# A change to a kernel

A Trainium2 kernel in raw Bass. Each change is traced through the code before it is run; then its result is given, and at the end why.

## The inputs

The reference program's inputs, by name, type and shape:

~~~text
x: float32 [2, 2048, 512]
ctx_1024: float32 [2, 128, 512]
mask_BxS2_ik0: int32 [2, 128]
g_xattn: float32 [1]
g_ffn: float32 [1]
L0_xattn_w_q: float32 [512, 512]
L0_xattn_w_kv: float32 [512, 1024]
L0_xattn_w_proj: float32 [512, 512]
L0_xattn_b_proj: float32 [512]
L0_xattn_g_x: float32 [512]
L0_xattn_b_x: float32 [512]
L0_xattn_g_kv: float32 [512]
L0_xattn_b_kv: float32 [512]
L0_ffn_ln_gamma: float32 [512]
L0_ffn_ln_beta: float32 [512]
L0_ffn_fc1_q: int32 [512, 2048]
L0_ffn_fc1_scales: float32 [4, 2048]
L0_ffn_fc1_bias: float32 [2048]
L0_ffn_fc2_q: int32 [2048, 512]
L0_ffn_fc2_scales: float32 [16, 512]
L0_ffn_fc2_bias: float32 [512]
~~~

## The kernel

This version passes the check below. Parts that the changes do not touch are left out, as marked.

~~~python
from contextlib import ExitStack
import numpy as np
import concourse.bass as bass
from concourse import mybir
F32 = mybir.dt.float32
F32R = mybir.dt.float32r
F16 = mybir.dt.float16
BF16 = mybir.dt.bfloat16
I32 = mybir.dt.int32
ALU = mybir.AluOpType
ACT = mybir.ActivationFunctionType
AX = mybir.AxisListType
P = 128
# ... lines 14 to 21 left out
def build(nc, x, ctx, mask, g_xattn, g_ffn, w_q, w_kv, w_proj, b_proj, g_x, b_x, g_kv, b_kv,
          ln_gamma, ln_beta, fc1_q, fc1_scales, fc1_bias, fc2_q, fc2_scales, fc2_bias, out):
    B, S, D = x.shape
    KEYS = ctx.shape[1]
    F = fc1_q.shape[1]
    KB = D // P
    FB = F // P
    TT = CHUNK // P
    NCHUNK = B * S // CHUNK
    SCALE = HEAD ** -0.5
# ... lines 32 to 35 left out
    x1_dram = nc.dram_tensor("x1_dram", (B, S, D), F32, kind="Internal").ap()
# ... lines 37 to 42 left out
    with ExitStack() as whole:
# ... lines 44 to 55 left out
        b2_rows = sb("b2_rows", [P, D], F32)
        x_in, x_norm = sb("x_in", [P, TT, D], F32), sb("x_norm", [P, TT, D], F32)
# ... lines 58 to 63 left out
        GROUP = 4
# ... lines 65 to 67 left out
        with ExitStack() as raw:
            s1_raw, q1_raw, s2_raw, q2_raw = (
                raw.enter_context(nc.sbuf_tensor(name, shape, dt)) for name, shape, dt in (
                    ("s1_raw", [P, FB // GROUP, KB, GROUP * P], F32), ("q1_raw", [P, FB // GROUP, KB, GROUP * P], I32),
                    ("s2_raw", [P, FB, D], F32), ("q2_raw", [P, FB, D], I32)))
# ... lines 73 to 76 left out
        with ExitStack() as attn:
            def ab(name, shape, dt):
                return sb(name, shape, dt, attn)
            wq_hi = ab("wq_hi", [P, KB, D], F32R)
            wp_hi, wp_lo = ab("wp_hi", [P, KB, D], F32R), ab("wp_lo", [P, KB, D], F32R)
            v_parts = [ab(f"v{n}", [P, B, D], BF16) for n in range(3)]
            minus_row = ab("minus_row", [P, HG, KEYS], F32R)
            wq_lo = ab("wq_lo", [P, KB, D], F32R)
            k_hi, k_lo = (ab(n, [P, B, KB, HG, KEYS], F32R) for n in ("k_hi", "k_lo"))
            fill_col = ab("fill_col", [P, B], F32)
            ones16 = ab("ones16", [P, HEAD], BF16)
            bp_rows = ab("bp_rows", [P, D], F32)
            max_row = [ab(f"max_row{n}", [P, CHUNK], F32R) for n in range(2)]
            attention(nc, locals())
        feed_forward(nc, locals())
def split_product(nc, out, stationary, moving, blocks=None):
    n = len(stationary)
    for k in blocks or range(n):
        (s_hi, s_lo), (m_hi, m_lo) = stationary[k], moving[k]
        nc.tensor.matmul(out, s_hi, m_hi, start=(k == 0), stop=False)
        nc.tensor.matmul(out, s_hi, m_lo, start=False, stop=False)
        last = nc.tensor.matmul(out, s_lo, m_hi, start=False, stop=(k == n - 1))
    return last
def attention(nc, env):
    g = env.get
    eps, pause, pool_pause, x1_stored = g("eps"), g("pause"), g("pool_pause"), g("x1_stored")
    (wq_hi, wq_lo, wp_hi, wp_lo, k_hi, k_lo, v_parts, fill_col, minus_row, ones16, bp_rows, max_row, ident, expo,
     gx_c, bx_c, gkv_c, bkv_c, x_chunks, x_tiles, x1_tiles, ctx, mask, cols, gates, half_gate, b2_rows) = (g(n) for n in (
         "wq_hi", "wq_lo", "wp_hi", "wp_lo", "k_hi", "k_lo", "v_parts", "fill_col", "minus_row", "ones16", "bp_rows",
         "max_row", "ident", "expo", "gx_c", "bx_c", "gkv_c", "bkv_c", "x_chunks", "x_tiles", "x1_tiles", "ctx", "mask",
         "cols", "gates", "half_gate", "b2_rows"))
    B, D, KB, FB, TT, KEYS, NCHUNK, SCALE = (g(n) for n in ("B", "D", "KB", "FB", "TT", "KEYS", "NCHUNK", "SCALE"))
    (x_in, x_norm, xt_f, xt_hi, xt_lo, stats, mean_var, ln_a, ln_r1, ln_b, ln_c, ln_r2, ln_s2, ln_r, u_scale, lng_c, lnb_c,
     x1_chunks) = (g(n) for n in ("x_in", "x_norm", "xt_f", "xt_hi", "xt_lo", "stats", "mean_var", "ln_a", "ln_r1", "ln_b",
                                  "ln_c", "ln_r2", "ln_s2", "ln_r", "u_scale", "lng_c", "lnb_c", "x1_chunks"))
    vectors = [g(n) for n in ("g_x", "b_x", "g_kv", "b_kv", "ln_gamma", "ln_beta", "fc1_bias")]
    NV = 6 * KB + FB
    UNITS = NCHUNK * KB
# ... lines 115 to 121 stand in the diff
        def sem(name):
            return scope.enter_context(nc.semaphore(name))
        q_f = [sb(f"q_f{n}", [P, CHUNK], F32) for n in range(2)]
        q_hi = [sb(f"q_hi{n}", [P, CHUNK], F32R) for n in range(4)]
        q_lo = [sb(f"q_lo{n}", [P, CHUNK], F32R) for n in range(4)]
        maxima = [sb(f"maxima{n}", [P, TT, HG], F32) for n in range(2)]
        with ExitStack() as early:
            def tmp(name, shape, dt):
                return early.enter_context(nc.sbuf_tensor(name, shape, dt))
            vec_rows = tmp("vec_rows", [NV, P], F32)
            ctx_sb = tmp("ctx_sb", [P, B, D], F32)
            ctx_t = tmp("ctx_t", [P, KB, B * KEYS], F32)
            mask_rows = tmp("mask_rows", [P, B * KEYS], I32)
            mask_col = tmp("mask_col", [P, B], I32)
            wkv = tmp("wkv", [P, KB, 2 * D], F32)
            wq_raw, wp_raw = tmp("wq_raw", [P, KB, D], F32), tmp("wp_raw", [P, KB, D], F32)
            valid, masked = tmp("valid", [P, B * KEYS], F32), tmp("masked", [P, B * KEYS], F32)
            n_valid, some_valid, divisor, inv_divisor, fill_a, var_eps, ctx_r = (
                tmp(n, [P, B], F32) for n in ("n_valid", "some_valid", "divisor", "inv_divisor", "fill_a",
                                              "c_var_eps", "c_rstd"))
            k_sum, k_mean = tmp("k_sum", [P, KB, B], F32), tmp("k_mean", [P, KB, B], F32)
            v_rest = tmp("v_rest", [P, B, D], F32)
            minus_f = tmp("minus_f", [P, HG, KEYS], F32)
            ctx_bn, ctx_mv = tmp("c_stats", [P, B, 6], F32), tmp("c_mean_var", [P, B, 2], F32)
            k_full = tmp("k_full", [P, KB, B * KEYS], F32)
        p_f = [sb(f"p_f{n}", [P, CHUNK], F32) for n in range(HG)]
        p_hi = [sb(f"p_hi{n}", [P, CHUNK], F16) for n in range(HG)]
        p_lo = [sb(f"p_lo{n}", [P, CHUNK], F16) for n in range(HG)]
        inv_den = sb("inv_den", [P, CHUNK], F32)
        o_f = [sb(f"o_f{n}", [P, CHUNK], F32) for n in range(2)]
        o_hi = [sb(f"o_hi{n}", [P, KB, CHUNK], F32R) for n in range(2)]
        o_lo = [sb(f"o_lo{n}", [P, KB, CHUNK], F32R) for n in range(2)]
        x_res = [sb(f"x_res{n}", [P, D], F32) for n in range(2)]
        x1_out = [sb(f"x1_out{n}", [P, D], F32) for n in range(2)]
        def psum(name):
            return scope.enter_context(nc.psum_tensor(name, [P, 512], F32))
        ps_max = [psum("ps_max0"), psum("ps_max1")]
        ps_s = [psum("ps_s0"), psum("ps_s1")]
        ps_o, ps_den = psum("ps_o"), psum("ps_den")
        ps_qm = psum("ps_qm")
        ps_xp = psum("ps_xp")
        ps_ctx, ps_cols = ps_max, ps_o
        ps_k, ps_v = [ps_s[0], ps_s[1], ps_den, ps_max[0]], [ps_o, ps_den]
        (vec_loaded, ctx_loaded, mask_loaded, gate_loaded, wkv_loaded, wq_loaded, wp_loaded, bias_loaded, ident_ready,
         pool_step, dve_step, vec_t, cols_ready, tanh_ready, ctx_stats, ctx_rstd, ctx_normed, ctx_turned, ctx_t_ready,
         k_done, k_taken, k_zeroed, v_done, wq_hi_ready, wq_lo_ready, wp_hi_ready, wp_lo_ready, bias_scaled,
         fill_ready, k_hi_ready, k_lo_ready, v_first, v_rest_ready, v_second, v_ready, wp_scaled, minus_ready, setup_over) = (sem(n) for n in (
             "vec_loaded", "ctx_loaded", "mask_loaded", "gate_loaded", "wkv_loaded", "wq_loaded", "wp_loaded",
             "bias_loaded", "ident_ready", "pool_step", "dve_step", "vec_t", "cols_ready", "tanh_ready", "ctx_stats",
             "ctx_rstd", "ctx_normed", "ctx_turned", "ctx_t_ready", "k_done", "k_taken", "k_zeroed", "v_done",
             "wq_hi_ready", "wq_lo_ready", "wp_hi_ready", "wp_lo_ready", "bias_scaled", "fill_ready", "k_hi_ready",
             "k_lo_ready", "v_first", "v_rest_ready", "v_second", "v_ready", "wp_scaled", "minus_ready", "setup_over"))
        x_loaded = sem("x_loaded")
        res_loaded = [sem("res_loaded0"), sem("res_loaded1")]
        (stats_some, stats_ready, ln_step, rstd_ready, norm_ready, xt_turned, xt_f_ready, xt_hi_ready, xt_lo_ready,
         q_done, q_f_ready, q_hi_ready, q_lo_ready, max_done, max_taken, max_turned, max_row_ready, s_done,
         p_f_ready, p_hi_ready, p_lo_dve, p_lo_pool, pv_done, den_inv, o_f_ready, o_hi_ready, o_lo_ready,
         proj_done, x1_ready, res_biased) = (sem(n) for n in (
             "stats_some", "stats_ready", "ln_step", "rstd_ready", "norm_ready", "xt_turned", "xt_f_ready",
             "xt_hi_ready", "xt_lo_ready", "q_done", "q_f_ready", "q_hi_ready", "q_lo_ready", "max_done",
             "max_taken", "max_turned", "max_row_ready", "s_done", "p_f_ready", "p_hi_ready", "p_lo_dve",
             "p_lo_pool", "pv_done", "den_inv", "o_f_ready", "o_hi_ready", "o_lo_ready", "proj_done", "x1_ready",
             "res_biased"))
        def real(i, k, n):
            return not isinstance(i, int) or 0 <= PER * i + k < n
        def every_step(eng, step, setup):
            for k in range(FIRST, PER):
                if k in setup:
                    setup[k]()
                step(0, k)
            with eng.Fori(1, LOOPS - 1) as i:
                for k in range(PER):
                    step(i, k)
            for k in range(LAST - PER * (LOOPS - 1)):
                step(LOOPS - 1, k)
        def load_vectors(eng, which):
            for n in which:
                v, at = vectors[n], n * KB
                eng.dma_start(vec_rows[at:at + v.shape[0] // P, :], v.rearrange("(n p) -> n p", p=P)).then_inc(vec_loaded, 16)
        def proj_bank(i, k):
            return ps_qm if not real(i, k + KB, UNITS) and k % 2 else ps_xp
        block = scope.enter_context(nc.Block())
        @block.sync
        def _(sp):
            def load_x(i, c):
                if real(i, KB * c, UNITS + KB):
                    n = 2 * i + c
                    source = x_chunks[c % 2, i + c // 2, :, :, :] if real(i, KB * c, UNITS) else x1_chunks[0, 0, :, :, :]
                    if not real(i, KB * c, UNITS):
                        for stored in x1_stored:
                            sp.wait_ge(stored, 16 * TT // 2)
                    sp.lower_val(source.offset * 4)
                    after(sp, norm_ready, TT * n)
                    sp.dma_start(x_in[:, :, :], source).then_inc(x_loaded, 16)
            def step(i, k):
                if isinstance(i, int) and PER * i + k == UNITS - 2:
                    sp.wait_ge(q_done, UNITS)
                    g("load_w1")(sp, 0)
                if k % KB == 0:
                    load_x(i, k // KB + 2)
                tile = k - 4
                if real(i, tile, UNITS):
                    c, t = tile // KB, tile % KB
                    source = x_tiles[c % 2, i + c // 2, t, :, :]
                    sp.lower_val(source.offset * 4)
                    after(sp, x1_ready, PER * i + tile - 1)
                    sp.dma_start(x_res[t % 2][:, :], source).then_inc(res_loaded[t % 2], 16)
                tile = k - 5
                if real(i, tile, UNITS):
                    c, t = tile // KB, tile % KB
                    target = x1_tiles[c % 2, i + c // 2, t, :, :]
                    sp.lower_val(target.offset * 4)
                    after(sp, x1_ready, PER * i + tile + 1)
                    sp.dma_start(target, x1_out[t % 2][:, :]).then_inc(x1_stored[t % 2], 16)
            def load_context():
# ... lines 237 to 244 stand in the diff
            every_step(sp, step, {-8: load_context, -7: load_weights})
        @block.tensor
        def _(pe):
            def queries(i, k, blocks):
                v, c, m = PER * i + k, (k // KB) % 2, k % KB
                if 0 in blocks:
                    after(pe, xt_hi_ready, KB * (2 * i + k // KB + 1))
                    after(pe, xt_lo_ready, KB * (2 * i + k // KB + 1))
                    after(pe, q_f_ready, v)
                    after(pe, max_row_ready, v - 1)
                block = slice(m * P, (m + 1) * P)
                last = split_product(nc, ps_qm[:, :], [(wq_hi[:, n, block], wq_lo[:, n, block]) for n in range(KB)],
                                     [(xt_hi[c][:, n, :], xt_lo[c][:, n, :]) for n in range(KB)], blocks)
                if KB - 1 in blocks:
                    last.then_inc(q_done, 1)
            def scores_for_max(i, k, tiles):
                v, b, m = PER * i + k, (k // KB) % 2, k % KB
                after(pe, q_hi_ready, v + 1)
                for t in tiles:
                    after(pe, max_taken, TT * v + t - 1)
                    nc.tensor.matmul(ps_max[t % 2][:, :], q_hi[k % 4][:, t * P:(t + 1) * P],
                                     k_hi[:, b, m, :, :].rearrange("p j n -> p (j n)"),
                                     start=True, stop=True).then_inc(max_done, 1)
            def turn_maxima(i, k):
                v = PER * i + k
                after(pe, max_taken, TT * (v + 1))
                after(pe, q_f_ready, v + 2 if real(i, k + 1, UNITS) else v + 1)
                after(pe, max_row_ready, v)
                for t in range(TT):
                    last = nc.tensor.transpose(ps_qm[0:HG, t * P:(t + 1) * P], maxima[k % 2][:, t, :], ident[:, :])
                last.then_inc(max_turned, 1)
            def scores(i, k, j):
                v, b, m = PER * i + k, (k // KB) % 2, k % KB
# ... lines 278 to 325 left out
            def step(i, k):
                first, second = range(KB // 2), range(KB // 2, KB)
                if real(i, k + 1, UNITS):
                    scores_for_max(i, k + 1, (0, 1))
                if real(i, k + 2, UNITS):
                    queries(i, k + 2, first)
                if real(i, k + 1, UNITS):
                    scores_for_max(i, k + 1, (2, 3))
                if real(i, k + 2, UNITS):
                    queries(i, k + 2, second)
                if real(i, k + AHEAD, UNITS + KB):
                    turn_x(i, k + AHEAD)
                if real(i, k - 1, UNITS):
                    weighted_values(i, k - 1)
                if real(i, k + 1, UNITS):
                    turn_maxima(i, k + 1)
                if real(i, k, UNITS):
                    scores(i, k, 0)
                    scores(i, k, 1)
                if real(i, k - 5, UNITS):
                    project(i, k - 5, first)
                if real(i, k, UNITS):
                    scores(i, k, 2)
                    scores(i, k, 3)
                if real(i, k - 5, UNITS):
                    project(i, k - 5, second)
            def turn_context():
                pe.wait_ge(ident_ready, 1)
                pe.wait_ge(vec_loaded, 16 * len(vectors))
                nc.tensor.transpose(ps_cols[:, 0:NV], vec_rows[:, :], ident[0:NV, 0:NV]).then_inc(vec_t, 1)
                pe.wait_ge(ctx_normed, 1)
                for k in range(KB):
                    if k >= 2:
                        pe.wait_ge(ctx_t_ready, k - 1)
                    for b in range(B):
                        last = nc.tensor.transpose(ps_ctx[k % 2][:, b * KEYS:(b + 1) * KEYS], ctx_sb[:, b, k * P:(k + 1) * P],
                                                   ident[:, :])
                    last.then_inc(ctx_turned, 1)
                pe.wait_ge(ctx_t_ready, KB)
            def keys(m):
                pe.wait_ge(wkv_loaded, 16)
                for k in range(KB):
                    last = nc.tensor.matmul(ps_k[m][:, 0:B * KEYS], wkv[:, k, m * P:(m + 1) * P], ctx_t[:, k, :],
# ... lines 369 to 379 stand in the diff
                        pe.wait_ge(k_taken, 3)
                    for k in range(KB):
                        last = nc.tensor.matmul(ps_v[b][:, :], ctx_t[:, k, b * KEYS:(b + 1) * KEYS], wkv[:, k, D:2 * D],
                                                start=(k == 0), stop=(k == KB - 1))
                    last.then_inc(v_done, 1)
            def first_maxima():
                pe.wait_ge(k_hi_ready, 1)
            def first_scores():
                pe.wait_ge(k_lo_ready, 1)
                pe.wait_ge(minus_ready, 1)
            def first_values():
                pe.wait_ge(v_ready, 1)
            def second_keys():
                pe.wait_ge(k_hi_ready, B)
            def second_keys_lo():
                pe.wait_ge(k_lo_ready, B)
# ... lines 396 to 402 stand in the diff
        def _(act):
            def take_queries(i, k):
                v = PER * i + k
                after(act, q_done, v + 1)
                after(act, s_done, HG * (v - 3))
                nc.scalar.activation(q_hi[k % 4][:, :], ps_qm[:, :], ACT.Identity, scale=SCALE).then_inc(q_hi_ready, 1)
                after(act, q_lo_ready, v - 1)
                nc.scalar.activation(q_f[k % 2][:, :], ps_qm[:, :], ACT.Identity, scale=SCALE).then_inc(q_f_ready, 1)
            def probabilities(i, k, j):
                v, b = PER * i + k, (k // KB) % 2
                if isinstance(i, int) and v == 0 and j == 0:
                    act.wait_ge(fill_ready, 1)
                    act.wait_ge(setup_over, 2)
                after(act, s_done, HG * v + j + 1)
                after(act, p_lo_dve if j < HG // 2 else p_lo_pool, HG // 2 * (v - 1) + j % (HG // 2) + 1)
                nc.scalar.activation(p_f[j][:, :], ps_s[j % 2][:, :], ACT.Exp, bias=fill_col[:, b:b + 1]).then_inc(p_f_ready, 1)
                after(act, pv_done, v)
                nc.scalar.activation(p_hi[j][:, :], ps_s[j % 2][:, :], ACT.Exp, bias=fill_col[:, b:b + 1]).then_inc(p_hi_ready, 1)
            def take_x(i, k):
                job, n = PER * i + k, k % KB
                gain, shift = (gx_c, bx_c) if real(i, k, UNITS) else (lng_c, lnb_c)
                after(act, xt_turned, job + 1)
                after(act, q_done, KB * (2 * i + k // KB - 1))
                nc.scalar.activation(xt_hi[k // KB % 2][:, n, :], ps_xp[:, :], ACT.Identity, bias=shift[:, n:n + 1],
                                     scale=gain[:, n:n + 1]).then_inc(xt_hi_ready, 1)
                after(act, xt_lo_ready, job - 1)
                nc.scalar.activation(xt_f[n % 2][:, :], ps_xp[:, :], ACT.Identity, bias=shift[:, n:n + 1],
                                     scale=gain[:, n:n + 1]).then_inc(xt_f_ready, 1)
            def take_maxima(i, k):
                v = PER * i + k
                after(act, max_turned, v + 1)
                after(act, s_done, HG * (v - 1))
                nc.scalar.copy(max_row[k % 2][0:HG, :], ps_qm[0:HG, :]).then_inc(max_row_ready, 1)
            def outputs_hi(i, k):
# ... lines 437 to 440 left out
            def step(i, k):
# ... lines 442 to 452 left out
            def small_loads():
                load_vectors(act, range(5, len(vectors)))
                act.dma_start(gates[:, 0:1], g("g_xattn").partition_broadcast(P)).then_inc(gate_loaded, 16)
                act.dma_start(gates[:, 1:2], g("g_ffn").partition_broadcast(P)).then_inc(gate_loaded, 16)
                act.dma_start(mask_rows[:, :], mask.rearrange("b k -> (b k)").partition_broadcast(P)).then_inc(mask_loaded, 16)
                for b in range(B):
                    act.dma_start(mask_col[:, b:b + 1], mask[b, :].rearrange("(k a) -> k a", a=1)).then_inc(mask_loaded, 16)
                act.wait_ge(gate_loaded, 32)
                nc.scalar.activation(gates[:, :], gates[:, :], ACT.Tanh).then_inc(tanh_ready, 1)
                act.wait_ge(tanh_ready, 1)
                nc.scalar.mul(half_gate[:, :], gates[:, 1:2], 0.5).then_inc(tanh_ready, 1)
                act.wait_ge(cols_ready, 1)
                for k in range(KB):
                    act.wait_ge(ctx_turned, k + 1)
                    nc.scalar.activation(ctx_t[:, k, :], ps_ctx[k % 2][:, 0:B * KEYS], ACT.Identity,
                                         bias=bkv_c[:, k:k + 1], scale=gkv_c[:, k:k + 1]).then_inc(ctx_t_ready, 1)
            def query_weights():
                act.wait_ge(wq_loaded, 16)
                nc.scalar.copy(wq_hi[:, :, :], wq_raw[:, :, :]).then_inc(wq_hi_ready, 1)
            def projection_weights():
                act.wait_ge(minus_ready, 1)
                act.wait_ge(wp_loaded, 16)
                nc.scalar.activation(wp_raw[:, :, :], wp_raw[:, :, :], ACT.Identity, scale=gates[:, 0:1]).then_inc(wp_scaled, 1)
                act.wait_ge(wp_scaled, 1)
                nc.scalar.copy(wp_hi[:, :, :], wp_raw[:, :, :]).then_inc(wp_hi_ready, 1)
                act.wait_ge(bias_loaded, 32)
                nc.scalar.activation(bp_rows[:, :], bp_rows[:, :], ACT.Identity, scale=gates[:, 0:1]).then_inc(bias_scaled, 1)
                nc.scalar.activation(b2_rows[:, :], b2_rows[:, :], ACT.Identity, scale=half_gate[:, :])
            def values_first_part():
                for b in range(B):
                    act.wait_ge(v_done, b + 1)
                    nc.scalar.copy(v_parts[0][:, b, :], ps_v[b][:, :]).then_inc(v_first, 1)
            def values_second_part():
                for b in range(B):
                    act.wait_ge(v_rest_ready, b + 1)
                    nc.scalar.copy(v_parts[1][:, b, :], v_rest[:, b, :]).then_inc(v_second, 1)
            def second_keys_hi():
                act.wait_ge(k_hi_ready, 1)
                for j in range(HG):
# ... lines 492 to 505 stand in the diff
            def invert_sums(i, k):
                v = PER * i + k
                after(dve, pv_done, v + 1)
                after(dve, o_f_ready, v)
                nc.vector.reciprocal(inv_den[:, :], ps_den[:, :]).then_inc(den_inv, 1)
            def normalise(i, k):
                v = PER * i + k
                after(dve, o_hi_ready, v - 1)
                after(dve, o_lo_ready, v - 1)
                after(dve, den_inv, v + 1)
                nc.vector.tensor_tensor(o_f[k % 2][:, :], ps_o[:, :], inv_den[:, :], ALU.mult).then_inc(o_f_ready, 1)
            def probabilities_lo(i, k, j):
                v = PER * i + k
                if isinstance(i, int) and v == 0 and j == 0:
                    dve.wait_ge(setup_over, 2)
                after(dve, p_f_ready, HG * v + j + 1)
                after(dve, p_hi_ready, HG * v + j + 1)
                nc.vector.tensor_tensor(p_lo[j][:, :], p_f[j][:, :], p_hi[j][:, :], ALU.subtract).then_inc(p_lo_dve, 1)
            def add_residual(i, k):
                tile = PER * i + k
                after(dve, proj_done, tile + 1)
                after(dve, res_biased, tile + 1)
                if real(i, k - 2, UNITS):
                    after(dve, x1_stored[k % 2], 8 * (tile - k % 2))
                nc.vector.tensor_tensor(x1_out[k % 2][:, :], proj_bank(i, k)[:, :], x_res[k % 2][:, :], ALU.add).then_inc(x1_ready, 1)
            def row_stats(i, c):
                if not real(i, KB * c, UNITS + KB):
                    return
                chunk = 2 * i + c
                after(dve, x_loaded, 16 * (chunk + 1))
                for t in range(TT):
                    nc.vector.bn_stats(stats[:, t, :], x_in[:, t, :]).then_inc(stats_some, 1)
                after(dve, rstd_ready, chunk)
                after(dve, stats_some, TT * (chunk + 1))
                nc.vector.memset(pause[:, :], 0.0)
                for t in range(TT):
                    last = nc.vector.bn_aggr(mean_var[:, t, :], stats[:, t, :])
                last.then_inc(stats_ready, 1)
            def normalise_rows(i, c):
                if not real(i, KB * c, UNITS + KB):
                    return
                chunk = 2 * i + c
                after(dve, rstd_ready, chunk + 1)
                after(dve, stats_ready, chunk + 1)
                after(dve, xt_turned, KB * chunk)
                for t in range(TT):
                    nc.vector.tensor_scalar(x_norm[:, t, :], x_in[:, t, :], mean_var[:, t, 0:1], ln_r[:, t:t + 1],
# ... lines 553 to 559 stand in the diff
                    normalise_rows(i, k // KB + 2)
                if real(i, k - 1, UNITS):
                    invert_sums(i, k - 1)
                if real(i, k, UNITS):
                    probabilities_lo(i, k, 0)
# ... lines 565 to 572 stand in the diff
                ins.then_inc(dve_step, 1)
                dve.wait_ge(dve_step, done[0])
            def context_rows():
                nc.vector.memset(k_hi[:, :, :, :, :].bitcast(F32), 0.0)
                dve.wait_ge(ctx_loaded, 16)
                for b in range(B):
                    last = nc.vector.bn_stats(ctx_bn[:, b, :], ctx_sb[:, b, :])
                link(last)
                for b in range(B):
                    last = nc.vector.bn_aggr(ctx_mv[:, b, :], ctx_bn[:, b, :])
                last.then_inc(ctx_stats, 1)
                dve.wait_ge(ctx_rstd, 1)
                for b in range(B):
                    last = nc.vector.tensor_scalar(ctx_sb[:, b, :], ctx_sb[:, b, :], ctx_mv[:, b, 0:1], ctx_r[:, b:b + 1],
                                                   ALU.subtract, ALU.mult)
                last.then_inc(ctx_normed, 1)
                dve.wait_ge(vec_t, 1)
                nc.vector.tensor_copy(cols[:, :], ps_cols[:, 0:NV]).then_inc(cols_ready, 1)
            def masks():
                dve.wait_ge(mask_loaded, 16 * (1 + B))
                nc.vector.tensor_scalar(masked[:, :], mask_rows[:, :], 0.0, None, ALU.is_equal)
                link(nc.vector.tensor_scalar(valid[:, :], mask_rows[:, :], 0.0, None, ALU.not_equal))
                link(nc.vector.reduce_sum(n_valid[:, :], valid[:, :].rearrange("p (b k) -> p b k", b=B), AX.X))
                nc.vector.tensor_scalar(some_valid[:, :], n_valid[:, :], 1.0, None, ALU.min)
                link(nc.vector.tensor_scalar(divisor[:, :], n_valid[:, :], 1.0, None, ALU.max))
                link(nc.vector.reciprocal(inv_divisor[:, :], divisor[:, :]))
                link(nc.vector.tensor_scalar(fill_a[:, :], mask_col[:, :], 0.0, FILL, ALU.is_equal, ALU.mult))
                nc.vector.tensor_tensor(fill_col[:, :], fill_a[:, :], some_valid[:, :], ALU.mult).then_inc(fill_ready, 1)
            def key_parts():
                dve.wait_ge(wq_hi_ready, 1)
                half = slice(0, KB // 2)
                nc.vector.tensor_tensor(wq_lo[:, half, :], wq_raw[:, half, :], wq_hi[:, half, :].bitcast(F32),
                                        ALU.subtract).then_inc(wq_lo_ready, 1)
                for m in range(KB):
                    dve.wait_ge(k_done, m + 1)
                    last = nc.vector.tensor_tensor(k_full[:, m, :], ps_k[m][:, 0:B * KEYS], valid[:, :], ALU.mult)
                    last.then_inc(k_taken, 1)
            def key_means():
                dve.wait_ge(k_taken, KB)
                link(nc.vector.reduce_sum(k_sum[:, :, :], k_full[:, :, :].rearrange("p m (b k) -> p m b k", b=B), AX.X))
                for b in range(B):
                    last = nc.vector.tensor_scalar(k_mean[:, :, b], k_sum[:, :, b], inv_divisor[:, b:b + 1], None, ALU.mult)
                link(last)
                for m in range(KB):
                    for b in range(B):
                        keys = slice(b * KEYS, (b + 1) * KEYS)
                        last = nc.vector.scalar_tensor_tensor(
                            out=k_full[:, m, keys], in0=masked[:, keys], scalar=k_mean[:, m, b:b + 1],
                            in1=k_full[:, m, keys], op0=ALU.mult, op1=ALU.add)
                link(last)
                for j in range(HG):
                    at = slice(HEAD * j, HEAD * (j + 1))
                    last = nc.vector.tensor_copy(k_hi[at, 0, :, j, :], k_full[at, :, 0:KEYS])
                last.then_inc(k_hi_ready, 1)
            def keys_lo(b):
                dve.wait_ge(k_hi_ready, b + 1)
                dve.wait_ge(k_zeroed, 1)
                for j in range(HG):
                    at = slice(HEAD * j, HEAD * (j + 1))
                    last = nc.vector.tensor_tensor(k_lo[at, b, :, j, :], k_full[at, :, b * KEYS:(b + 1) * KEYS],
                                                   k_hi[at, b, :, j, :].bitcast(F32), ALU.subtract)
                last.then_inc(k_lo_ready, 1)
            def value_parts():
                for b in range(B):
                    dve.wait_ge(v_first, b + 1)
                    nc.vector.tensor_tensor(v_rest[:, b, :], ps_v[b][:, :], v_parts[0][:, b, :], ALU.subtract).then_inc(v_rest_ready, 1)
                for b in range(B):
                    dve.wait_ge(v_second, b + 1)
# ... lines 641 to 647 stand in the diff
            def queries_lo(i, k):
                v = PER * i + k
                after(pool, q_f_ready, v + 1)
                after(pool, s_done, HG * (v - 3))
                nc.gpsimd.tensor_tensor(q_lo[k % 4][:, :], q_f[k % 2][:, :], q_hi[k % 4][:, :].bitcast(F32),
                                        ALU.subtract).then_inc(q_lo_ready, 1)
            def bias_residual(i, k):
                tile = PER * i + k
                after(pool, res_loaded[k % 2], 8 * (tile - k % 2) + 16)
                nc.gpsimd.tensor_tensor(x_res[k % 2][:, :], x_res[k % 2][:, :], bp_rows[:, :], ALU.add).then_inc(res_biased, 1)
            def outputs_lo(i, k):
                v, c, m = PER * i + k, (k // KB) % 2, k % KB
                after(pool, o_hi_ready, v + 1)
                after(pool, proj_done, KB * (2 * i + k // KB - 1))
                nc.gpsimd.tensor_tensor(o_lo[c][:, m, :], o_f[k % 2][:, :], o_hi[c][:, m, :].bitcast(F32),
                                        ALU.subtract).then_inc(o_lo_ready, 1)
            def x_lo(i, k):
                c, n, chunk = k // KB, k % KB, 2 * i + k // KB
                after(pool, xt_f_ready, PER * i + k + 1)
                after(pool, q_done, KB * (chunk - 1))
                nc.gpsimd.tensor_tensor(xt_lo[c % 2][:, n, :], xt_f[n % 2][:, :], xt_hi[c % 2][:, n, :].bitcast(F32),
                                        ALU.subtract).then_inc(xt_lo_ready, 1)
            def probabilities_lo(i, k, j):
                v = PER * i + k
                if isinstance(i, int) and v == 0 and j == 2:
                    pool.wait_ge(setup_over, 2)
                after(pool, p_f_ready, HG * v + j + 1)
                after(pool, p_hi_ready, HG * v + j + 1)
                nc.gpsimd.tensor_tensor(p_lo[j][:, :], p_f[j][:, :], p_hi[j][:, :], ALU.subtract).then_inc(p_lo_pool, 1)
            def row_scales(i, c):
                if not real(i, KB * c, UNITS + KB):
                    return
                chunk = 2 * i + c
                after(pool, stats_ready, chunk + 1)
# ... lines 682 to 701 left out
            def step(i, k):
# ... lines 703 to 720 left out
            def constants():
                link(nc.gpsimd.memset(ident[:, :], 0.0))
                nc.gpsimd.affine_select(out=ident[:, :], in_=ident[:, :], compare_op=ALU.not_equal, fill=1.0, base=0,
                                        pattern=[[-1, P]], channel_multiplier=1).then_inc(ident_ready, 1)
# ... lines 725 to 753 left out
            every_step(pool, step, {-8: constants, -6: maxima_constants, -4: query_weights_lo, -1: projection_weights_lo,
                              4: first_outputs})
def feed_forward(nc, env):
# ... lines 757 to 765 left out
    D, KB, FB, TT, NCHUNK, GROUP = (g(n) for n in ("D", "KB", "FB", "TT", "NCHUNK", "GROUP"))
# ... lines 767 to 770 left out
    with ExitStack() as scope:
# ... lines 772 to 776 left out
        w2_hi, w2_lo = sb("w2_hi", [P, FB, D], F32R), sb("w2_lo", [P, FB, D], F32R)
        x1 = [g("x_in"), sb("x1_1", [P, TT, D], F32)]
        w_f = [sb(f"w_f{n}", [P, 2 * D], F32) for n in range(2)]
# ... lines 780 to 796 left out
        def every_step(eng, step):
            for k in range(-2, PER):
                step(0, k)
            with eng.Fori(1, LOOPS - 1) as i:
                for k in range(PER):
                    step(i, k)
            for k in range(PER + LAG + 1):
                step(LOOPS - 1, k)
        def real(i, k):
            return not isinstance(i, int) or 0 <= PER * i + k < STEPS
# ... lines 807 to 826 left out
        def _(sp):
            def load_w2(n):
                blocks = slice(GROUP * n, GROUP * (n + 1))
                sp.dma_start(q2_raw[:, blocks, :], fc2_q.rearrange("(f p) d -> p f d", p=P)[:, blocks, :])\
                    .then_inc(w2_loaded[n], 16)
                sp.dma_start(s2_raw[:, blocks, :], fc2_scales[blocks, :].partition_broadcast(P)).then_inc(w2_loaded[n], 16)
            def step(i, k):
                c, f = k // FB, k % FB
                if isinstance(i, int) and i == 0 and k == -2:
                    for n in range(FB // GROUP):
                        if n > 0:
                            load_w1(sp, n)
                        load_w2(n)
                if f == LOAD and real(i, FB * (c + 1)):
                    chunk = 2 * i + c + 1
                    if isinstance(i, int) and i == 0 and c == 0:
                        for stored in g("x1_stored"):
                            sp.wait_ge(stored, 16 * TT * NCHUNK // 2)
                    source = x1_chunks[(c + 1) % 2, i + (c + 1) // 2, :, :, :]
                    sp.lower_val(source.offset * 4)
                    after(sp, out_stored[(c + 1) % 2], 16 * (i + (c + 1) // 2))
                    sp.dma_start(x1[(c + 1) % 2][:, :, :], source)\
                        .then_inc(x1_loaded[(c + 1) % 2], 16)
                if f == EVACUATE and real(i, FB * (c - 1)):
                    chunk = 2 * i + c - 1
                    target = out_chunks[(c - 1) % 2, i + (c - 1) // 2, :, :, :]
                    sp.lower_val(target.offset * 4)
                    after(sp, out_ready, TT * (chunk + 1))
                    sp.dma_start(target, x1[(c - 1) % 2][:, :, :]).then_inc(out_stored[(c - 1) % 2], 16)
            every_step(sp, step)
            for s in out_stored:
                sp.wait_ge(s, 16 * (NCHUNK // 2))
        @block.tensor
        def _(pe):
# ... lines 861 to 895 left out
            def step(i, k):
# ... lines 897 to 902 left out
            every_step(pe, step)
        @block.scalar
        def _(act):
# ... lines 906 to 912 left out
            def step(i, k):
# ... lines 914 to 930 left out
            every_step(act, step)
        @block.vector
        def _(dve):
# ... lines 934 to 971 left out
            def step(i, k):
# ... lines 973 to 1007 left out
            every_step(dve, step)
        @block.gpsimd
        def _(pool):
            def step(i, k):
# ... lines 1012 to 1040 left out
            every_step(pool, step)
# ... lines 1042 to 1058 left out
~~~

## The check

Each version is built for the chip and then run in the instruction-level simulator with its race detector on. The run must end, and the outputs must be finite and agree with the reference within bounds. A version can fail by a data race, a semaphore race, a deadlock, NaN or inf, wrong values, a read of memory that it has not written, or a refusal by the build. The simulator fills memory that was never written with NaN and refuses most reads of bytes that still belong to an earlier tile.

## Change 1, to the kernel above

~~~diff
--- before.py
+++ after.py
@@ -115,7 +115,7 @@
     PER = 2 * KB
     LOOPS = UNITS // PER
     AHEAD = KB + 2
-    FIRST, LAST = -2 * KB, UNITS + 5
+    FIRST, LAST = -2 * KB, UNITS + 6
     with ExitStack() as scope:
         def sb(name, shape, dt):
             return scope.enter_context(nc.sbuf_tensor(name, shape, dt))
@@ -237,8 +237,10 @@
                 sp.dma_start(ctx_sb[:, :, :], ctx.rearrange("b p d -> p b d")).then_inc(ctx_loaded, 16)
                 load_vectors(sp, range(0, 5))
             def load_weights():
-                sp.dma_start(wkv[:, :, :], g("w_kv").rearrange("(k p) n -> p k n", p=P)).then_inc(wkv_loaded, 16)
+                w_kv = g("w_kv").rearrange("(k p) n -> p k n", p=P)
+                sp.dma_start(wkv[:, :, 0:D], w_kv[:, :, 0:D]).then_inc(wkv_loaded, 16)
                 sp.dma_start(wq_raw[:, :, :], g("w_q").rearrange("(k p) n -> p k n", p=P)).then_inc(wq_loaded, 16)
+                sp.dma_start(wkv[:, :, D:2 * D], w_kv[:, :, D:2 * D]).then_inc(wkv_loaded, 16)
                 sp.dma_start(wp_raw[:, :, :], g("w_proj").rearrange("(k p) n -> p k n", p=P)).then_inc(wp_loaded, 16)
                 sp.dma_start(bp_rows[:, :], g("b_proj").partition_broadcast(P)).then_inc(bias_loaded, 16)
                 sp.dma_start(b2_rows[:, :], g("fc2_bias").partition_broadcast(P)).then_inc(bias_loaded, 16)
@@ -369,11 +371,11 @@
                                             start=(k == 0), stop=(k == KB - 1))
                 last.then_inc(k_done, 1)
             def first_queries():
-                keys(3)
                 values()
                 pe.wait_ge(wq_hi_ready, 1)
                 pe.wait_ge(wq_lo_ready, 2)
             def values():
+                pe.wait_ge(wkv_loaded, 32)
                 pe.wait_ge(cols_ready, 1)
                 for b in range(B):
                     if b == 1:
@@ -396,7 +398,7 @@
             def first_projection():
                 pe.wait_ge(wp_hi_ready, 1)
                 pe.wait_ge(wp_lo_ready, 1)
-            every_step(pe, step, {-8: turn_context, -4: lambda: keys(0), -3: lambda: [keys(m) for m in (1, 2)],
+            every_step(pe, step, {-8: turn_context, -6: lambda: [keys(m) for m in (0, 1)], -5: lambda: keys(2), -4: lambda: keys(3),
                                   -2: first_queries, -1: first_maxima, 0: first_scores, 1: first_values,
                                   3: second_keys, 4: second_keys_lo, 5: first_projection})
         @block.scalar
@@ -492,14 +494,14 @@
                     at = slice(HEAD * j, HEAD * (j + 1))
                     last = nc.scalar.copy(k_hi[at, 1, :, j, :], k_full[at, :, KEYS:2 * KEYS])
                 last.then_inc(k_hi_ready, 1)
-            every_step(act, step, {-8: small_loads, -4: query_weights, -2: projection_weights, -1: values_first_part,
+            every_step(act, step, {-8: small_loads, -5: query_weights, -2: projection_weights, -1: values_first_part,
                                    0: values_second_part, 1: second_keys_hi})
         @block.vector
         def _(dve):
-            def take_max(i, k):
+            def take_max(i, k, tiles):
                 v = PER * i + k
                 after(dve, max_turned, v - 1)
-                for t in range(TT):
+                for t in tiles:
                     after(dve, max_done, TT * v + t + 1)
                     nc.vector.reduce_max(maxima[k % 2][:, t, :], ps_max[t % 2][:, :].rearrange("p (j n) -> p j n", j=HG),
                                          AX.X).then_inc(max_taken, 1)
@@ -553,7 +555,11 @@
                                             ALU.subtract, ALU.mult).then_inc(norm_ready, 1)
             def step(i, k):
                 if real(i, k + 1, UNITS):
-                    take_max(i, k + 1)
+                    take_max(i, k + 1, (0, 1))
+                if real(i, k - 6, UNITS):
+                    add_residual(i, k - 6)
+                if real(i, k + 1, UNITS):
+                    take_max(i, k + 1, (2, 3))
                 if k % KB == 0:
                     row_stats(i, k // KB + 2)
                 if k % KB == 1:
@@ -565,8 +571,6 @@
                     probabilities_lo(i, k, 1)
                 if real(i, k - 1, UNITS):
                     normalise(i, k - 1)
-                if real(i, k - 5, UNITS):
-                    add_residual(i, k - 5)
             done = [0]
             def link(ins):
                 done[0] += 1
@@ -641,7 +645,7 @@
                     last = nc.vector.tensor_tensor(v_parts[2][:, b, :], v_rest[:, b, :], v_parts[1][:, b, :], ALU.subtract)
                 last.then_inc(v_ready, 1)
                 nc.vector.memset(pause[:, :], 0.0).then_inc(setup_over, 1)
-            every_step(dve, step, {-8: context_rows, -7: masks, -3: key_parts, -2: key_means, -1: lambda: keys_lo(0),
+            every_step(dve, step, {-8: context_rows, -7: masks, -4: lambda: [key_parts(), key_means()], -1: lambda: keys_lo(0),
                                    0: value_parts, 3: lambda: keys_lo(1)})
         @block.gpsimd
         def _(pool):
~~~

### Trace

1. The diff, hunk by hunk.
   - `LAST` goes from `UNITS + 5` to `UNITS + 6`, one more trailing step on every engine.
   - `load_weights`: the `wkv` load becomes two DMAs, columns `0:D` and `D:2 * D`. Each increments `wkv_loaded` by 16, with the `wq_raw` load issued between them.
   - `first_queries` loses `keys(3)`; `values` gains `wait_ge(wkv_loaded, 32)`.
   - PE setup: `keys(0)`, `keys(1)` at -6, `keys(2)` at -5, `keys(3)` at -4.
   - ACT: `query_weights` moves from -4 to -5.
   - DVE: `take_max` takes a tile list; `add_residual` moves from the end of the step at `k - 5` to between two `take_max` halves at `k - 6`; `key_parts` and `key_means` run together at -4.

2. Sizes. `ps_k` has four banks indexed by `m` and `first_maxima` follows four key blocks, so KB = 4, D = 512 and PER = 8. `tiles` (0,1),(2,3) fits TT = 4. FIRST = -8.

3. Tail of the loop. The last iteration runs `range(LAST - PER * (LOOPS - 1))`, which is 14 steps, k = 0..13. `add_residual(i, k - 6)` at k = 13 gives tile 7 of that iteration, global UNITS - 1. At k = 13, `real(i, k - 5, UNITS)` tests UNITS and is false, so PE's printed work is empty. For `row_stats` at k = 12, c = 5 and KB*c = 20 lies past UNITS + KB in that iteration, so it returns. Every tile is added once.

4. Can the later `add_residual` block the PE? In step k DVE runs `take_max(k+1, (0,1))`, then waits for `proj_done` of tile k-6. PE issues that projection in step k-1 (`project(i, k - 5, second)`), behind nothing that needs DVE step k's later work. PE's `scores_for_max(k+1, (2,3))` waits `max_taken` at `TT * v + t - 1`; for t = 2 that is one tile of this unit, which the first half supplies, and for t = 3 two tiles. The halves match the PE's own split. PE's internal waits in `project` and `turn_x` are left out.

5. Does SP form a cycle with it? SP step k-1 stores tile k-6 after `x1_ready` reaches its count, which DVE gives in step k before `row_stats`. SP can then issue `load_x` for step k, which `row_stats` in DVE step k needs. The residual for tile k-6 was loaded in SP step k-2. The chain advances. The `x1_out` reuse wait, `8 * (tile - k % 2)` on `x1_stored[k % 2]`, keeps its parity because the shift is by whole arguments: for tile 2 it waits 16, tile 0's store. In rolled iterations `k - 6` is negative at first, and Python's `% 2` still gives 0 or 1. No hang appears in the printed lines.

6. PSUM in the prelude. `keys(0)` and `keys(1)` write `ps_s[0]`, `ps_s[1]`, unused before. `keys(2)` writes `ps_den`. `keys(3)` writes `ps_max[0]`, also `ps_ctx[0]`; `turn_context` ends with `pe.wait_ge(ctx_t_ready, KB)`, after ACT's last read. `values` with b = 1 reuses `ps_den` behind `pe.wait_ge(k_taken, 3)`. `values` with b = 0 uses `ps_o` behind `cols_ready`. Unit 0's maxima write `ps_max[0]` only after `k_hi_ready`, hence after `k_taken` 4. The banks are ordered.

7. DVE at -4 waits `wq_hi_ready` (ACT at -5) and `k_done` 1 to 4 (PE at -6, -5, -4). PE's steps -6 and -5 contain `turn_x(0)` and `turn_x(1)`, whose rows come from DVE step -7 (`normalise_rows`, c = 0), already done. ACT's `take_x` and Pool's `x_lo` precede on their own queues. Pool's setup bodies are left out. No cycle is visible.

8. Now `wkv_loaded`. Before the change one DMA gave 16, and `pe.wait_ge(wkv_loaded, 16)` in `keys` could mean only that DMA. After it, SP issues the K half (+16), the `wq_raw` load, then the V half (+16), with no wait on SP between them. Can `wait_ge(wkv_loaded, 16)` be met by something other than the K half's full increment?

9. The Trainium skill's DMA page says each participating SDMA engine posts its own +1, that completion is not FIFO per issuing engine, and that with two DMAs in flight on one semaphore a wait for the first's 16 can pass on early increments of the second. Here 12 from the K half and 4 from the V half make 16, with four engines of the K half still writing `wkv[:, :, 0:D]`. `keys(0)` then reads those columns as `wkv[:, k, m * P:(m + 1) * P]`.

10. Could another line order this? PE before `keys(0)` waits `ident_ready`, `vec_loaded`, `ctx_normed` and `ctx_t_ready`. `vec_loaded` and `ctx_loaded` concern other DMAs; none speaks for `wkv`. Being issued first on the same queue does not order completion either. `values` waiting 32, the full total, is sound for the V half, but it stands after all four `keys` calls.

11. Comparison with the other shared semaphores printed: `vec_loaded`, `mask_loaded`, `gate_loaded` and `bias_loaded` are waited at their totals. `res_loaded` and `x1_stored` are split in two, with reuse held by `x1_ready` or by the prior store. `x_loaded` is paced by `norm_ready`. The only printed intermediate wait with both increments in flight is the one in `keys`.

12. Weighing. The move of `add_residual` and the bank reuse close on printed lines. The ambiguous `wait_ge(wkv_loaded, 16)` holds from the first trip, since two unordered DMAs can meet it. The unprotected read of `wkv` follows from the same wait, so the semaphore race should be met first. The forecast is that the race detector refuses this wait in the prelude, at `keys(0)`.

Verdict before the run: it fails with a semaphore race (chance of passing: 9 in 100).

### Result

The version failed with a semaphore race.

~~~text
SemaphoreRace: PE (I-279) waits for semaphore $114 wkv_loaded >= 16, which can be met by SP (I-59) (incremented it to 16) and also by SP (I-61) (incremented it to 32): on hardware the wait may pass after either.
~~~

## Trying a fix

Steps 8 and 9 found it: PE's wait `wkv_loaded` >= 16 in `keys` is I-279, and the two `wkv` halves are SP's I-59 (to 16) and I-61 (to 32). The V half needs its own semaphore, so both split loads and the early key blocks stay.

~~~diff
--- before.py
+++ after.py
@@ -173,4 +173,5 @@
              "k_lo_ready", "v_first", "v_rest_ready", "v_second", "v_ready", "wp_scaled", "minus_ready", "setup_over"))
         x_loaded = sem("x_loaded")
+        wv_loaded = sem("wv_loaded")
         res_loaded = [sem("res_loaded0"), sem("res_loaded1")]
         (stats_some, stats_ready, ln_step, rstd_ready, norm_ready, xt_turned, xt_f_ready, xt_hi_ready, xt_lo_ready,
@@ -241,5 +242,5 @@
                 sp.dma_start(wkv[:, :, 0:D], w_kv[:, :, 0:D]).then_inc(wkv_loaded, 16)
                 sp.dma_start(wq_raw[:, :, :], g("w_q").rearrange("(k p) n -> p k n", p=P)).then_inc(wq_loaded, 16)
-                sp.dma_start(wkv[:, :, D:2 * D], w_kv[:, :, D:2 * D]).then_inc(wkv_loaded, 16)
+                sp.dma_start(wkv[:, :, D:2 * D], w_kv[:, :, D:2 * D]).then_inc(wv_loaded, 16)
                 sp.dma_start(wp_raw[:, :, :], g("w_proj").rearrange("(k p) n -> p k n", p=P)).then_inc(wp_loaded, 16)
                 sp.dma_start(bp_rows[:, :], g("b_proj").partition_broadcast(P)).then_inc(bias_loaded, 16)
@@ -376,5 +377,5 @@
                 pe.wait_ge(wq_lo_ready, 2)
             def values():
-                pe.wait_ge(wkv_loaded, 32)
+                pe.wait_ge(wv_loaded, 16)
                 pe.wait_ge(cols_ready, 1)
                 for b in range(B):
~~~

Each semaphore now counts one DMA, so 16 can only mean that its whole half has landed: `keys` reads columns `0:D`, `values` reads `D:2 * D`. The patch costs one more semaphore, and number 114 leaves room below 256. The larger risk is a fault hidden so far in the later `add_residual`, whose PSUM bank reuse rests partly on left-out waits in `turn_x` and `project`. The printed order closes, so a pass is likely. Chance of passing: 89 in 100.

The patched version passed the check.

The run confirms that one semaphore per half clears the semaphore race, with both split loads and the early key blocks kept; it was not run on a chip. The patch cures the fault and gives up one more semaphore and no overlap. The forecast's "number 114 leaves room below 256" proves nothing: 114 is `wkv_loaded`'s own number, and many semaphores are created after it. The moved `add_residual` was not tested alone.

## Why change 1 failed

When two DMAs each add 16 to one semaphore, the increment that a wait for at least 16 did not count is safe only when it is ordered after that wait, or after the increment that the wait counted. The V half's was ordered after neither. The rule is the simulator's; the Trainium skill's DMA page gives the reason on hardware in step 9. A chip could thus read stale `wkv` columns in the key matmuls (not run). Before the change one DMA loaded all of `wkv`, so 16 had one source.

The trace in hindsight. Steps 8 to 10 hold and decided it. Step 11's totals recount: 7 vector loads, 1 + B mask loads, 2 gate loads, 2 bias loads. Steps 4 and 7 rest partly on left-out lines (`project`, `turn_x`, the ACT and Pool steps), and KB = 4 in step 2 is inferred. The failing result does not settle those doubts. The patched version passes with the moved `add_residual`, the earlier `keys` calls and `LAST` untouched, so together they pass the simulator check; that says nothing of a chip.

To carry over. When one load is split into two DMAs, check each wait below the new total on their shared semaphore: if both can be in flight, that value no longer shows which one landed, so give each half its own semaphore, wait for the total, or issue the second DMA only after the first has landed or after the wait has passed.
